# A change to a kernel

A Trainium2 kernel in Tile for eight cores. Each change is traced through the code before it is run; then its result is given, and at the end why.

## The inputs

From the reference program:

~~~python
kernel_name = 'mk_flamingo_gated_d1_seqx_r4_3ae2ac'
~~~

The reference program's inputs, by name, type and shape, before any split over the cores:

~~~text
x: bfloat16 [8, 512, 256]
ctx_1024: bfloat16 [8, 512, 256]
g_xattn: bfloat16 [1]
g_ffn: bfloat16 [1]
L0_xattn_Wq: bfloat16 [256, 256]
L0_xattn_bq: bfloat16 [256]
L0_xattn_Wk: bfloat16 [256, 256]
L0_xattn_bk: bfloat16 [256]
L0_xattn_Wv: bfloat16 [256, 256]
L0_xattn_bv: bfloat16 [256]
L0_xattn_Wo: bfloat16 [256, 256]
L0_xattn_bo: bfloat16 [256]
L0_ffn_clip_x: bfloat16 [1]
L0_ffn_clip_down: bfloat16 [1]
L0_ffn_w_gate: bfloat16 [704, 256]
L0_ffn_w_up: bfloat16 [704, 256]
L0_ffn_w_down: bfloat16 [256, 704]
~~~

## The kernel

This version passes the check below.

~~~python
import contextlib
import ml_dtypes
import numpy as np
import concourse.bass as bass
import concourse.tile as tile
from concourse import mybir
from concourse.libnrt import CoreAddress, get_dma_mask_from_physical, logical_to_physical_core_id
F32 = mybir.dt.float32
BF16 = mybir.dt.bfloat16
F16 = mybir.dt.float16
I8 = mybir.dt.int8
ALU = mybir.AluOpType
ACT = mybir.ActivationFunctionType
AX = mybir.AxisListType
ENG = mybir.EngineType
MAGIC = 12582912.0
C16 = 1536.0
ALL = ("core_a", "core_b", "hbm")
GRP = [list(range(8))]
def input_shard_spec():
    return {"x": (None, ALL, None), "ctx_1024": (None, ALL, None)}
def kernel(tc, ins, outs):
    nc = tc.nc
    out = outs[0]
    x, ctx = ins["x"], ins["ctx_1024"]
    V, S, G, T = nc.vector, nc.scalar, nc.gpsimd, nc.tensor
    cm = np.zeros((128, 132), np.float32)
    p = np.arange(128)
    cm[:, :128] = np.eye(128)
    cm[:, 128] = (p % 32) < 16
    cm[:, 129] = (p % 32) >= 16
    cm[:, 130] = -cm[:, 129]
    cdram = nc.inline_tensor(cm)
    bdram = nc.inline_tensor(np.eye(128).astype(ml_dtypes.bfloat16))
    es = contextlib.ExitStack()
    with es:
        cp = es.enter_context(tc.sbuf_pool(name="const", bufs=1))
        wp = es.enter_context(tc.sbuf_pool(name="work", bufs=1))
        ps = es.enter_context(tc.psum_pool(name="ps", bufs=1))
        psc_ctx = tc.psum_pool(name="psc", bufs=1)
        psc = psc_ctx.__enter__()
        cx = cp.tile([128, 4, 256], BF16, name="cx")
        xt = cp.tile([128, 4, 256], BF16, name="xt")
        identb = cp.tile([128, 128], BF16, name="identb")
        cst = cp.tile([128, 132], F32, name="cst")
        w_sb = {n: cp.tile([128, 2, 256], BF16, name="w" + n) for n in ("Wq", "Wk", "Wv", "Wo")}
        def ld_w(eng, n):
            eng.dma_start(out=w_sb[n][:], in_=ins["L0_xattn_" + n][:, :].rearrange("(c p) n -> p c n", p=128))
        nc.sync.dma_start(out=cx[:], in_=ctx[:, :, :].flatten().rearrange("(t p d) -> p t d", p=128, d=256))
        nc.scalar.dma_start(out=identb[:], in_=bdram[:])
        ld_w(nc.sync, "Wk")
        nc.sync.dma_start(out=xt[:], in_=x[:, :, :].flatten().rearrange("(t p d) -> p t d", p=128, d=256))
        nc.sync.dma_start(out=cst[:], in_=cdram[:])
        ld_w(nc.sync, "Wq")
        ld_w(nc.sync, "Wv")
        wgu = cp.tile([128, 2, 6, 256], BF16, name="wgu")
        wd = cp.tile([128, 2, 704], BF16, name="wd")
        for i, n in enumerate(("L0_ffn_w_gate", "L0_ffn_w_up")):
            nc.sync.dma_start(out=wgu[:, i, 0:5, :], in_=ins[n][0:640, :].rearrange("(c p) d -> p c d", p=128))
            nc.sync.dma_start(out=wgu[0:64, i, 5, :], in_=ins[n][640:704, :])
        nc.sync.dma_start(out=wd[:], in_=ins["L0_ffn_w_down"][:, :].rearrange("(c p) i -> p c i", p=128))
        ld_w(nc.sync, "Wo")
        bq3 = cp.tile([1, 2, 256], BF16, name="bq3")
        nc.scalar.dma_start(out=bq3[:, 1, :], in_=ins["L0_xattn_bk"][:].unsqueeze(0))
        nc.scalar.dma_start(out=bq3[:, 0, :], in_=ins["L0_xattn_bq"][:].unsqueeze(0))
        bo = cp.tile([128, 256], BF16, name="bo")
        bvb = cp.tile([128, 256], BF16, name="bvb")
        sc4 = cp.tile([128, 4], BF16, name="sc4")
        identf = cst[:, :128]
        identh = cp.tile([128, 128], F16, name="identh")
        one1 = cp.tile([1, 128], BF16, name="one1")
        tbf = cp.tile([128, 256], F32, name="tbf")
        tbh = cp.tile([128, 2, 256], F16, name="tbh")
        th512 = cp.tile([128, 1], F32, name="th512")
        ones16 = cp.tile([128, 1], F16, name="ones16")
        negc = cp.tile([128, 1], F32, name="negc")
        mhalf = cp.tile([128, 4], F32, name="mhalf")
        c16 = cp.tile([128, 1], F32, name="c16")
        dummy = cp.tile([128, 1], F32, name="dummy")
        Qbd = wp.tile([128, 4, 8, 4, 64], F16, name="Qbd")
        wkd = cp.tile([128, 2, 16, 2, 16], BF16, name="wkd")
        wqd = cp.tile([128, 2, 16, 2, 16], BF16, name="wqd")
        bqkd = cp.tile([1, 2, 16, 2, 16], BF16, name="bqkd")
        bqkf = cp.tile([128, 2, 4], F32, name="bqkf")
        front = wp.tile([128, 8192], F16, name="front", tag="E3")
        mKA = front[:, 0:1024].rearrange("p (i k q b) -> p i k q b", i=16, k=2, q=4)
        mKB = front[:, 1024:2048].rearrange("p (i k q b) -> p i k q b", i=16, k=2, q=4)
        xnT = front[:, 2048:4096].rearrange("p (a c t) -> p a c t", a=2, c=2)
        mV = front[0:64, 4096:6144].rearrange("p (b d) -> p b d", b=8)
        KA = wp.tile([128, 8, 16, 2, 4, 8], F16, name="KA")
        KB = wp.tile([128, 8, 16, 2, 4, 8], F16, name="KB")
        Vs = wp.tile([128, 4, 8, 256], F16, name="Vs")
        def dup_w(dst, n, eng):
            for d in range(2):
                eng.tensor_copy(out=dst[:, :, :, d, :], in_=w_sb[n][:].rearrange("p c (h d) -> p c h d", d=16))
        with tc.manual_schedule(engines={ENG.PE, ENG.Activation, ENG.DVE, ENG.Pool}):
            wz = cp.tile([128, 512], BF16, name="wz")
            def warm(n, tag="m"):
                pw = (ps if tag == "m" else psc).tile([128, 512], F32, name="pw", tag=tag, bufs=4 if tag == "m" else 2)
                for _ in range(n):
                    T.matmul(pw[:], lhsT=wz[:, 0:128], rhs=wz[:], start=True, stop=True)
            V.memset(wz[:], 0.0)
            G.memset(negc[:], -3.0)
            G.memset(one1[:], 1.0)
            G.memset(ones16[:], 1.0)
            S.activation(out=dummy[:], in_=negc[:], func=ACT.Exp)
            V.memset(Qbd[:, 0:3], 0.0)
            nc.gpsimd.dma_start(out=bvb[:], in_=ins["L0_xattn_bv"][:].partition_broadcast(128))
            for i, n in enumerate(("g_xattn", "g_ffn", "L0_ffn_clip_x", "L0_ffn_clip_down")):
                nc.gpsimd.dma_start(out=sc4[:, i:i + 1], in_=ins[n][:].partition_broadcast(128))
            nc.gpsimd.dma_start(out=bo[:], in_=ins["L0_xattn_bo"][:].partition_broadcast(128))
            G.memset(mhalf[:], -0.5)
            G.memset(Qbd[:, 3], 0.0)
            G.memset(c16[:], C16)
            warm(7)
            cT = wp.tile([128, 2, 512], BF16, name="cT")
            ptc = []
            for dc in range(2):
                pt = ps.tile([128, 512], BF16, name="ptc", tag="m", bufs=4)
                for t in range(4):
                    T.transpose(pt[:, t * 128:(t + 1) * 128], cx[:, t, dc * 128:(dc + 1) * 128], identb[:])
                ptc.append(pt)
            dup_w(wkd, "Wk", V)
            S.copy(out=cT[:, 0], in_=ptc[0][:])
            V.tensor_copy(out=cT[:, 1], in_=ptc[1][:])
            for d in range(2):
                V.tensor_copy(out=bqkd[:, :, :, d, :], in_=bq3[:, 0:2].rearrange("p c (h d) -> p c h d", d=16))
            pb0 = psc.tile([128, 2, 4], F32, name="pb0", tag="sc", bufs=2)
            for i in range(2):
                for qd in range(4):
                    T.matmul(pb0[:, i, qd:qd + 1], lhsT=bqkd[:, i, qd * 4:qd * 4 + 4].rearrange("p a b c -> p (a b c)"), rhs=one1[:, 0:1], start=True, stop=True)
            V.tensor_copy(out=bqkf[:], in_=pb0[:])
            st1 = wp.tile([128, 4, 6], F32, name="st1")
            mv = wp.tile([128, 4, 2], F32, name="mv1")
            ve1 = wp.tile([128, 4], F32, name="ve1")
            rs = wp.tile([128, 4], F32, name="rs1")
            for t in range(4):
                V.bn_stats(out=st1[:, t, :], in_=xt[:, t, :])
            for t in range(4):
                V.bn_aggr(out=mv[:, t, :], in_=st1[:, t, :])
            V.tensor_scalar(out=ve1[:], in0=mv[:, :, 1], scalar1=1e-5, scalar2=None, op0=ALU.add)
            for t in range(4):
                G.tensor_tensor(out=rs[:, t:t + 1], in0=ve1[:, t:t + 1], in1=mhalf[:, t:t + 1], op=ALU.pow)
            bqs = cp.tile([128, 4], F32, name="bqs")
            for qd in range(4):
                pk = ps.tile([128, 8, 2, 2, 16], F32, name="pk", tag="m", bufs=4)
                for dc in range(2):
                    T.matmul(pk[:], lhsT=wkd[:, dc, qd * 4:qd * 4 + 4].rearrange("p a b c -> p (a b c)"), rhs=cT[:, dc, :], start=dc == 0, stop=dc == 1)
                for kp, m_ in enumerate((mKA, mKB)):
                    S.activation(out=m_[:, :, :, qd, :].rearrange("p i k b -> p b k i"), in_=pk[:, :, kp], func=ACT.Identity, bias=bqkf[:, 1, qd:qd + 1])
            V.tensor_scalar(out=bqs[:], in0=bqkf[:, 0, :], scalar1=0.25, scalar2=None, op0=ALU.mult)
            ccm = tc.collective(replica_groups=GRP, shared_outs=[KA[:], KB[:], Vs[:]], sems=3)
            cc = ccm.__enter__()
            flat = "p r i k q b -> p r (i k q b)"
            for K_, m_, sem in ((KA, mKA, cc.sems[0]), (KB, mKB, cc.sems[1])):
                inc = cc.remote_dma_broadcast_einops(K_[:].rearrange(flat), m_.rearrange("p i k q b -> p (i k q b)"), remote_sem=sem, repeat="R p f -> S p R f")
                cc.wait_inc(sem, inc, acquire=[K_[:]])
            xn = wp.tile([128, 4, 256], F32, name="xn")
            for t in range(4):
                V.tensor_scalar(out=xn[:, t, :], in0=xt[:, t, :], scalar1=mv[:, t, 0:1], scalar2=rs[:, t:t + 1],
                                op0=ALU.subtract, op1=ALU.mult)
            dup_w(wqd, "Wq", G)
            warm(3)
            pts = [ps.tile([128, 512], F32, name="pt", tag="m", bufs=4) for dc in range(2)]
            for t in range(4):
                for dc in range(2):
                    T.transpose(pts[dc][:, t * 128:(t + 1) * 128], xn[:, t, dc * 128:(dc + 1) * 128], identf)
            for dc in range(2):
                S.copy(out=xnT[:, 0, dc, :], in_=pts[dc][:])
                V.tensor_tensor(out=xnT[:, 1, dc, :], in0=pts[dc][:], in1=xnT[:, 0, dc, :], op=ALU.subtract)
            warm(2)
            V.tensor_copy(out=identh[:], in_=identf)
            th = cp.tile([128, 4], F32, name="th")
            S.activation(out=th[:, 0:2], in_=sc4[:, 0:2], func=ACT.Tanh)
            S.activation(out=th[:, 2:4], in_=sc4[:, 2:4], func=ACT.Tanh, scale=0.5)
            pqs = []
            for qd in range(4):
                pq = ps.tile([128, 512], F32, name="pq", tag="m", bufs=4)
                n = 0
                for hl in range(2):
                    for dc in range(2):
                        T.matmul(pq[:], lhsT=wqd[:, dc, qd * 4:qd * 4 + 4].rearrange("p a b c -> p (a b c)"), rhs=xnT[:, hl, dc, :], start=n == 0, stop=n == 3)
                        n += 1
                pqs.append(pq)
            def q1(qd):
                qh = front[:, 6144 + 512 * (qd % 2):6656 + 512 * (qd % 2)]
                tq_ = wp.tile([128, 512], F32, name="qt", tag="qf", bufs=2)
                S.activation(out=qh, in_=pqs[qd][:], func=ACT.Identity, scale=0.25, bias=bqs[:, qd:qd + 1])
                G.tensor_scalar(out=tq_[:], in0=qh, scalar1=cst[:, 130:131], scalar2=bqs[:, qd:qd + 1], op0=ALU.mult, op1=ALU.add)
                return tq_
            def q2(qd, tq_):
                qs = front[:, 7168 + 512 * (qd % 2):7680 + 512 * (qd % 2)]
                V.scalar_tensor_tensor(out=qs, in0=pqs[qd][:], scalar=0.25, in1=tq_[:], op0=ALU.mult, op1=ALU.add)
                for hh in range(4):
                    o = Qbd[32 * hh:32 * hh + 32, qd, :, hh, :]
                    i_ = qs[32 * hh:32 * hh + 32, :].rearrange("p (b q) -> p b q", b=8)
                    if hh == 3:
                        S.copy(out=o, in_=i_)
                    else:
                        (G if hh == 2 else V).tensor_copy(out=o, in_=i_)
            t0_ = q1(0)
            t1_ = q1(1)
            q2(0, t0_)
            t0_ = q1(2)
            q2(1, t1_)
            t1_ = q1(3)
            q2(2, t0_)
            q2(3, t1_)
            def vproj(i):
                pv = ps.tile([128, 256], F32, name="pv", tag="m", bufs=4)
                for dc in range(2):
                    T.matmul(pv[:], lhsT=cT[:, dc, i * 128:i * 128 + 128], rhs=w_sb["Wv"][:, dc, :], start=dc == 0, stop=dc == 1)
                for j in range(2):
                    V.tensor_tensor(out=mV[:, 2 * i + j, :], in0=pv[64 * j:64 * j + 64, :], in1=bvb[64 * j:64 * j + 64, :], op=ALU.add)
            def vsend():
                inc = 0
                for kc in range(4):
                    inc += cc.remote_dma_broadcast_einops(Vs[:, kc].rearrange("p b d -> p (b d)"), mV[kc * 16:kc * 16 + 16].rearrange("p b d -> p (b d)"),
                                                          remote_sem=cc.sems[2], repeat="R p f -> S (R p) f")
                cc.wait_inc(cc.sems[2], inc, acquire=[Vs[:]])
                ccm.__exit__(None, None, None)
            V.tensor_scalar(out=th512[:], in0=th[:, 0:1], scalar1=512.0, scalar2=None, op0=ALU.mult)
            sg = cp.tile([128, 2], F32, name="sg")
            V.tensor_scalar(out=sg[:], in0=th[:, 2:4], scalar1=1.0, scalar2=0.5 / 127.0, op0=ALU.add, op1=ALU.mult)
            nsg = cp.tile([128, 1], F32, name="nsg")
            V.tensor_scalar(out=nsg[:], in0=sg[:, 0:1], scalar1=-1.0, scalar2=None, op0=ALU.mult)
            def kview(kc, qd, b):
                return (KA, KB)[kc // 2][:, :, :, kc % 2, qd, b].rearrange("p r i -> p (r i)")
            E = [wp.tile([128, 8, 1024], F16, name=f"E{kc}") for kc in range(4)]
            rr = wp.tile([128, 4, 64], F32, name="rr")
            rb = wp.tile([128, 4, 1, 64], F16, name="rb")
            am = wp.tile([128, 14], F32, name="am")
            ainv = wp.tile([128, 14], F32, name="ainv")
            wo_par = cp.tile([128, 2, 2, 256], BF16, name="wo_par")
            pS = {}
            def scores(s):
                kc, b = divmod(s, 8)
                pe = psc.tile([128, 1024], F32, name="pe", tag="sc", bufs=2)
                for qd in range(4):
                    if s == 0:
                        warm(4 if qd < 2 else 3)
                    T.matmul(pe[:, qd * 256:(qd + 1) * 256], lhsT=kview(kc, qd, b),
                             rhs=Qbd[:, qd, b].rearrange("p a q -> p (a q)"), start=True, stop=True)
                w = 512 if s == 31 else 1024
                for o in range(0, 1024, w):
                    S.activation(out=E[kc][:, b, o:o + w], in_=pe[:, o:o + w], func=ACT.Exp, bias=negc[:])
            def pre(eng, kc, b):
                pp = wp.tile([128, 1024], F16, name="pp", bufs=2)
                eng.tensor_tensor(out=pp[:], in0=E[kc][:, b], in1=E[kc][:, b + 1], op=ALU.add)
                return pp[:]
            def sums(kc, src, first=False, last=False):
                if first:
                    pS[kc] = ps.tile([128, 64], F32, name="pS", tag="m", bufs=4)
                for g in range(16):
                    T.matmul(pS[kc][:], lhsT=identh[:], rhs=src[:, g * 64:(g + 1) * 64], start=first and g == 0, stop=last and g == 15)
            po2 = {}
            def av(kc, b):
                if b // 2 not in po2:
                    po2[b // 2] = ps.tile([128, 2, 2, 2, 64], F32, name="po", tag="m", bufs=4)
                po = po2[b // 2]
                for half in range(2):
                    for j in range(4):
                        hp = half * 4 + j
                        T.matmul(po[32 * j:32 * j + 32, half, :, b % 2, :], lhsT=Vs[:, kc, b, 32 * hp:32 * hp + 32],
                                 rhs=E[kc][:, b, hp * 128:hp * 128 + 128],
                                 start=kc == 0 and b % 2 == 0 and half == 0,
                                 stop=kc == 3 and b % 2 == 1 and half == 1, tile_position=(0, 32 * j))
            def recips(kc):
                V.reciprocal(out=rr[:, kc], in_=pS[kc][:])
                V.tensor_scalar(out=rb[:, kc, 0, :], in0=rr[:, kc], scalar1=th512[:], scalar2=None, op0=ALU.mult)
            def mult(eng, kc, b):
                ev = E[kc][:, b].rearrange("p (g q) -> p g q", q=64)
                eng.tensor_tensor(out=ev, in0=ev, in1=rb[:, kc].to_broadcast([128, 16, 64]), op=ALU.mult)
            okh = wp.tile([128, 4, 64], F16, name="okh")
            cnt = wp.tile([128, 2], F16, name="cnt")
            okn = wp.tile([1, 1], mybir.dt.int32, name="okn")
            def guard(k0, k1):
                V.tensor_scalar(out=okh[:, k0:k1], in0=rr[:, k0:k1], scalar1=1.0 / 6.0e4, scalar2=None, op0=ALU.is_ge)
                V.scalar_tensor_tensor(out=okh[:, k0:k1], in0=rr[:, k0:k1], scalar=50.0, in1=okh[:, k0:k1], op0=ALU.is_le, op1=ALU.mult,
                                       accum_out=cnt[:, k0 // 3:k0 // 3 + 1])
            def wquant(i, c):
                if i < 2:
                    tq = wp.tile([128, 256], F16, name="tq", bufs=2)
                    src, sc = wgu[:, i, c, :], ainv[:, i * 6 + c:i * 6 + c + 1]
                else:
                    tq = wp.tile([128, 704], F16, name="tq2")
                    src, sc = wd[:, c, :], ainv[:, 12 + c:13 + c]
                G.tensor_scalar(out=tq[:], in0=src, scalar1=sc, scalar2=C16, op0=ALU.mult, op1=ALU.add)
                G.tensor_scalar(out=src, in0=tq[:], scalar1=1.0, scalar2=-C16, op0=ALU.mult, op1=ALU.add)
            def bias_prep():
                G.tensor_scalar(out=tbf[:], in0=bo[:], scalar1=th[:, 0:1], scalar2=0.0, op0=ALU.mult, op1=ALU.add)
                G.tensor_copy(out=tbh[:, 0, :], in_=tbf[:])
                G.tensor_tensor(out=tbh[:, 1, :], in0=tbf[:], in1=tbh[:, 0, :], op=ALU.subtract)
            wjobs = [(i, c) for i in range(2) for c in range(6)] + [(2, 0), (2, 1)]
            pend = {}
            EARLY = {18: (0, 0), 20: (0, 2), 23: (1, 0), 26: (1, 2), 28: (2, 0), 31: (2, 2)}
            G.memset(wgu[64:128, :, 5, :], 0.0)
            for s in range(32):
                kc, b = divmod(s, 8)
                scores(s)
                if s < 4:
                    vproj(s)
                if b in (5, 6):
                    sums(kc, pend[kc, 2 * b - 10], first=b == 5)
                elif kc and b == 0:
                    sums(kc - 1, pend[kc - 1, 4])
                elif kc and b == 1:
                    sums(kc - 1, pend[kc - 1, 6], last=True)
                if s in (0, 5, 12):
                    i0, i1, w_ = {0: (0, 6, wgu[:, 0]), 5: (6, 12, wgu[:, 1]), 12: (12, 14, wd[:])}[s]
                    V.tensor_reduce(out=am[:, i0:i1], in_=w_, axis=AX.X, op=ALU.max, apply_absolute_value=True)
                    V.tensor_scalar(out=am[:, i0:i1], in0=am[:, i0:i1], scalar1=1e-30, scalar2=1.0 / 127.0, op0=ALU.max, op1=ALU.mult)
                    V.reciprocal(out=ainv[:, i0:i1], in_=am[:, i0:i1])
                elif s == 7:
                    for par in range(2):
                        V.tensor_scalar(out=wo_par[:, par], in0=w_sb["Wo"][:], scalar1=cst[:, 128 + par:129 + par], scalar2=None, op0=ALU.mult)
                if kc and b == 0:
                    pend[kc - 1, 6] = pre(V, kc - 1, 6)
                if b == 4:
                    pend[kc, 2] = pre(V, kc, 2)
                if b == 6:
                    pend[kc, 4] = pre(V, kc, 4)
                if kc and b == 2:
                    recips(kc - 1)
                if 10 <= s < 18:
                    mult(V, 0, s - 10)
                elif 18 <= s < 24:
                    mult(V, 1, s - 18)
                elif 26 <= s < 32:
                    mult(V, 2, s - 26)
                if s == 29:
                    guard(0, 3)
                if s in EARLY:
                    kc_, b_ = EARLY[s]
                    av(kc_, b_)
                    av(kc_, b_ + 1)
                if s == 0:
                    bias_prep()
                if s == 4:
                    vsend()
                if b == 2:
                    pend[kc, 0] = pre(G, kc, 0)
                elif s in (19, 21):
                    mult(G, 1, 6 + (s == 21))
                elif s in (27, 29):
                    mult(G, 2, 6 + (s == 29))
                elif wjobs and s >= 3:
                    wquant(*wjobs.pop(0))
            assert not wjobs, wjobs
            wguT = wp.tile([128, 2, 2, 640], BF16, name="wguT")
            wmix = wp.tile([128, 2, 2, 64], BF16, name="wmix")
            wdT = wp.tile([128, 6, 256], BF16, name="wdT")
            def wguT_make(i):
                for dc in range(2):
                    pt = ps1.tile([128, 1024], BF16, name="ptw", tag="s1", bufs=4)
                    for c in range(6):
                        T.transpose(pt[:, c * 128:(c + 1) * 128], wgu[:, i, c, dc * 128:(dc + 1) * 128], identb[:])
                    (V.tensor_copy if dc else S.copy)(out=wguT[:, i, dc], in_=pt[:, 0:640])
                    (V.tensor_copy if dc else S.copy)(out=wmix[:, dc, i], in_=pt[:, 640:704])
            def wdT_make(ic):
                n = 128 if ic < 5 else 64
                pt = ps.tile([128, 256], BF16, name="ptd", tag="m", bufs=4)
                for c in range(2):
                    T.transpose(pt[:n, c * 128:(c + 1) * 128], wd[:, c, ic * 128:ic * 128 + n], identb[:])
                S.copy(out=wdT[:n, ic, :], in_=pt[:n, :])
            sums(3, pend[3, 4])
            sums(3, E[3][:, 6])
            sums(3, E[3][:, 7], last=True)
            recips(3)
            guard(3, 4)
            mult(V, 3, 0)
            mult(G, 3, 2)
            rest = [(kc, b) for b in range(4, 8) for kc in range(3)]
            for a_ in rest:
                av(*a_)
            pf = psc.tile([1, 1], F32, name="pf", tag="sc", bufs=2)
            for i in range(2):
                T.matmul(pf[:], lhsT=cnt[:, i:i + 1], rhs=ones16[:], start=i == 0, stop=i == 1)
            S.copy(out=okn[:], in_=pf[:])
            mult(V, 3, 1)
            NB = 3
            warm(3, "sc")
            OT = wp.tile([128, 2, 4, 2, 2, 128], F16, name="OT")
            xc = wp.tile([128, 4, 256], F32, name="xc")
            x1 = xc
            xn2 = wp.tile([128, 4, 256], F32, name="xn2", tag="xn")
            mxr = wp.tile([128, 4], F32, name="mxr")
            mx4 = wp.tile([128, 4], F32, name="mx4")
            st2 = wp.tile([128, 4, 6], F32, name="st2")
            mv2 = wp.tile([128, 4, 2], F32, name="mv2")
            ve2 = wp.tile([128, 4], F32, name="ve2")
            rs2 = wp.tile([128, 4], F32, name="rs2")
            py = {}
            px2 = {}
            def exact_softmax():
                mx5 = wp.tile([128, 5, 64], F32, name="mx5", tag="cT")
                mxp = mx5[:, 4]
                sd = xn2
                def rescore(kc, b):
                    pe = psc.tile([128, 1024], F32, name="pe", tag="sc", bufs=2)
                    for qd in range(4):
                        T.matmul(pe[:, qd * 256:(qd + 1) * 256],
                                 lhsT=(KA, KB)[kc // 2][:, :, :, kc % 2, qd, bass.ds(b, 1)].rearrange("p r i o -> p (r i o)"),
                                 rhs=Qbd[:, qd, bass.ds(b, 1)].rearrange("p o a q -> p (o a q)"), start=True, stop=True)
                    return pe
                V.memset(mx5[:], -3.0e38)
                with tc.For_i(0, 16, hint_engines=()) as i_:
                        b = i_ % 8
                        for kc in range(4):
                            pe = rescore(kc, b)
                            V.tensor_reduce(out=mxp, in_=pe[:].rearrange("p (g q) -> p q g", q=64), axis=AX.X, op=ALU.max)
                            V.tensor_tensor(out=mx5[:, kc], in0=mx5[:, kc], in1=mxp, op=ALU.max)
                            V.tensor_tensor(out=sd[:].rearrange("p t (g q) -> p (t g) q", q=64), in0=pe[:].rearrange("p (g q) -> p g q", q=64),
                                            in1=mx5[:, kc].unsqueeze(1).to_broadcast([128, 16, 64]), op=ALU.subtract)
                            S.activation(out=E[kc][:, bass.ds(b, 1)].rearrange("p o f -> p (o f)"), in_=sd[:].rearrange("p t d -> p (t d)"), func=ACT.Exp)
                for kc in range(4):
                    V.tensor_reduce(out=mxp, in_=E[kc][:].rearrange("p b (g q) -> p q b g", q=64), axis=AX.XY, op=ALU.add)
                    V.reciprocal(out=rr[:, kc], in_=mxp)
                    V.tensor_scalar(out=rb[:, kc, 0, :], in0=rr[:, kc], scalar1=th512[:], scalar2=None, op0=ALU.mult)
                    nb = 8 if kc < 3 else NB
                    e_ = E[kc][:, 0:nb].rearrange("p b (g q) -> p (b g) q", q=64)
                    V.tensor_tensor(out=e_, in0=e_, in1=rb[:, kc].to_broadcast([128, nb * 16, 64]), op=ALU.mult)
                osb = KA[:].rearrange("p r i k q b -> p (r i k q b)").bitcast(F32)[:, 0:2048].rearrange("p (b h r q) -> p b h r q", b=8, h=2, r=2)
                with tc.For_i(0, 8, hint_engines=()) as b:
                    pd = psc.tile([128, 2, 512], F32, name="pe", tag="sc", bufs=2)
                    for half in range(2):
                        for kc in range(3):
                            T.matmul(pd[:, half, :], lhsT=Vs[:, kc, bass.ds(b, 1), half * 128:half * 128 + 128].rearrange("p o d -> p (o d)"),
                                     rhs=E[kc][:, bass.ds(b, 1), half * 512:half * 512 + 512].rearrange("p o f -> p (o f)"), start=kc == 0, stop=kc == 2)
                        for j in range(4):
                            V.tensor_copy(out=osb[32 * j:32 * j + 32, bass.ds(b, 1), half].rearrange("p o r q -> p (o r q)"), in_=pd[32 * j:32 * j + 32, half, j * 128:j * 128 + 128])
                for bp in range(4):
                    for half in range(2):
                        V.tensor_copy(out=po2[bp][:, half].rearrange("p r b q -> p b r q"), in_=osb[:, 2 * bp:2 * bp + 2, half])
            flag = nc.values_load(okn[:])
            with tc.If(flag < 128 * 256):
                exact_softmax()
            psc_ctx.__exit__(None, None, None)
            ps1 = es.enter_context(tc.psum_pool(name="ps1", bufs=1, reuse_waits="tile"))
            def pin(bp):
                return po2[bp][:].rearrange("p h r b q -> p (h r b q)")
            def ohl(hl, bp):
                return OT[:, hl, bp].rearrange("p h r q -> p (h r q)")
            def o_hi(bp):
                S.activation(out=ohl(0, bp), in_=pin(bp), func=ACT.Copy, scale=1.0 / 512)
            def o_lo(bp):
                V.scalar_tensor_tensor(out=ohl(1, bp), in0=pin(bp), scalar=1.0 / 512, in1=ohl(0, bp), op0=ALU.mult, op1=ALU.subtract)
            def wo_pre(bp):
                py[bp] = ps1.tile([128, 256], F32, name="py", tag="s1", bufs=4)[:]
                T.matmul(py[bp], lhsT=identb[:], rhs=xt[:, bp, :], start=True, stop=False)
                for hl in range(2):
                    T.matmul(py[bp], lhsT=identh[:], rhs=tbh[:, hl, :], start=False, stop=False)
            def wo(bp):
                for hl in range(2):
                    for half in range(2):
                        for par in range(2):
                            T.matmul(py[bp], lhsT=OT[:, hl, bp, half, par, :], rhs=wo_par[:, par, half, :],
                                     start=False, stop=hl + half + par == 3)
            def ln2a(t):
                V.bn_stats(out=st2[:, t, :], in_=py[t])
                V.bn_aggr(out=mv2[:, t, :], in_=st2[:, t, :])
                V.tensor_scalar(out=ve2[:, t:t + 1], in0=mv2[:, t, 1:2], scalar1=1e-5, scalar2=None, op0=ALU.add)
                G.tensor_tensor(out=rs2[:, t:t + 1], in0=ve2[:, t:t + 1], in1=mhalf[:, t:t + 1], op=ALU.pow)
                S.activation(out=xc[:, t, :], in_=py[t], func=ACT.Identity, scale=-1.0, bias=mv2[:, t, 0:1])
            def ln2b(t):
                V.tensor_reduce(out=mxr[:, t:t + 1], in_=xc[:, t, :], axis=AX.X, op=ALU.max, apply_absolute_value=True)
            def ln2c(t):
                G.tensor_scalar(out=xn2[:, t, :], in0=xc[:, t, :], scalar1=rs2[:, t:t + 1], scalar2=0.0, op0=ALU.mult, op1=ALU.add)
                for dc in range(2):
                    if t == 0:
                        px2[dc] = ps.tile([128, 512], F32, name="px2", tag="m", bufs=4)
                    T.transpose(px2[dc][:, t * 128:(t + 1) * 128], xn2[:, t, dc * 128:(dc + 1) * 128], identf)
            for b in range(NB, 7):
                mult(V, 3, b)
            mult(G, 3, 7)
            wo_pre(0)
            wo_pre(1)
            for bp in range(4):
                av(3, 2 * bp)
                av(3, 2 * bp + 1)
                o_hi(bp)
                o_lo(bp)
            wo_pre(2)
            wo(0)
            wo_pre(3)
            wo(1)
            ln2a(0)
            wo(2)
            ln2a(1)
            ln2b(0)
            wo(3)
            ln2a(2)
            ln2b(1)
            ln2c(0)
            ln2c(1)
            ln2a(3)
            ln2b(2)
            ln2b(3)
            V.tensor_tensor(out=mx4[:], in0=mxr[:], in1=rs2[:], op=ALU.mult)
            wguT_make(0)
            def allmax(part, n, nm):
                g8 = wp.tile([128, 8, n], F32, name="g8" + nm)
                with tc.collective(replica_groups=GRP, shared_outs=[g8[:]], sems=1) as cc:
                    (recv,) = cc.sems
                    inc = cc.remote_dma_broadcast_einops(g8[:], part, remote_sem=recv, repeat="R p f -> S p R f")
                    if nm == "x":
                        during_x()
                    cc.wait_inc(recv, inc, acquire=[g8[:]])
                m1 = wp.tile([128, 1], F32, name="m1" + nm)
                V.tensor_reduce(out=m1[:], in_=g8[:].rearrange("p r f -> p (r f)"), axis=AX.X, op=ALU.max)
                pm = ps.tile([128, 128], F32, name="pm" + nm, tag="m", bufs=4)
                T.matmul(pm[:], lhsT=m1[:].to_broadcast([128, 128]), rhs=identf, start=True, stop=True)
                m2 = wp.tile([128, 1], F32, name="m2" + nm)
                V.tensor_reduce(out=m2[:], in_=pm[:], axis=AX.X, op=ALU.max)
                return m2
            def during_x():
                ln2c(2)
                ln2c(3)
                wguT_make(1)
                S.activation(out=dummy[:], in_=negc[:], func=ACT.Silu)
                warm(2)
            gx = allmax(mx4[:], 4, "x")
            for t in range(4):
                G.tensor_scalar(out=xc[:, t, :], in0=xc[:, t, :], scalar1=-1.0, scalar2=mv2[:, t, 0:1], op0=ALU.mult, op1=ALU.add)
            eva = wp.tile([128, 4, 8, 256], BF16, name="eva", tag="KA")
            ev = [eva[:, t] for t in range(4)]
            G.memset(eva[:].rearrange("p t r d -> p (t r d)").bitcast(F32), 0.0)
            sx = wp.tile([128, 1], F32, name="sx")
            V.tensor_scalar(out=sx[:], in0=gx[:], scalar1=1e-30, scalar2=nsg[:], op0=ALU.max, op1=ALU.mult)
            isx = wp.tile([128, 1], F32, name="isx")
            V.reciprocal(out=isx[:], in_=sx[:])
            xq = [wp.tile([128, 512], F16, name=f"xq{dc}") for dc in range(2)]
            xq8 = wp.tile([128, 2, 512], I8, name="xq8", tag="E0")
            warm(4)
            V.tensor_scalar(out=xq8[:, 0], in0=px2[0][:], scalar1=isx[:], scalar2=None, op0=ALU.mult)
            S.activation(out=xq8[:, 1], in_=px2[1][:], func=ACT.Copy, scale=isx[:])
            for dc in range(2):
                V.tensor_copy(out=xq[dc][:], in_=xq8[:, dc])
            sgu = wp.tile([128, 12], F32, name="sgu")
            V.tensor_scalar(out=sgu[:], in0=am[:, 0:12], scalar1=sx[:], scalar2=-1.0, op0=ALU.mult, op1=ALU.mult)
            h = wp.tile([128, 6, 512], F32, name="h", tag="E1")
            hm = wp.tile([128, 6], F32, name="hm")
            G.memset(hm[:], 0.0)
            G.memset(h[64:128, 5, :], 0.0)
            swdB = wp.tile([128, 256], F32, name="swdB")
            for ic in range(6):
                pl, tg = (ps1, "s1") if ic % 2 == 0 else (ps, "m")
                pg = [pl.tile([128, 512], F32, name="pg", tag=tg, bufs=4)[:] for _ in range(2 if ic < 5 else 1)]
                for i in range(len(pg)):
                    for dc in range(2):
                        w_ = wguT[:, i, dc, ic * 128:ic * 128 + 128] if ic < 5 else wmix[:, dc].rearrange("p i c -> p (i c)")
                        T.matmul(pg[i], lhsT=w_, rhs=xq[dc][:], start=dc == 0, stop=dc == 1)
                n = 128 if ic < 5 else 64
                up = pg[1] if ic < 5 else pg[0][64:128]
                sl = wp.tile([128, 512], F32, name="sl", tag="qf", bufs=2)
                S.activation(out=sl[:n], in_=pg[0][:n, :], func=ACT.Silu, scale=sgu[:n, ic:ic + 1])
                if ic in (0, 2):
                    us = wp.tile([128, 512], F32, name="us", tag="pp", bufs=2)
                    S.activation(out=us[:], in_=up, func=ACT.Copy, scale=sgu[:, 6 + ic:7 + ic])
                    G.tensor_tensor(out=h[:, ic, :], in0=us[:], in1=sl[:], op=ALU.mult)
                else:
                    V.scalar_tensor_tensor(out=h[:n, ic, :], in0=up, scalar=sgu[:n, 6 + ic:7 + ic], in1=sl[:n],
                                           op0=ALU.mult, op1=ALU.mult)
                for k in {1: (1, 0), 3: (3, 2), 4: (4,), 5: (5,)}.get(ic, ()):
                    m = 128 if k < 5 else 64
                    V.tensor_reduce(out=hm[:m, k:k + 1], in_=h[:m, k, :], axis=AX.X, op=ALU.max, apply_absolute_value=True)
            pb = ps.tile([128, 256], F32, name="pb", tag="m", bufs=4)
            for c in range(2):
                T.matmul(pb[:, c * 128:(c + 1) * 128], lhsT=am[:, 12 + c:13 + c].to_broadcast([128, 128]), rhs=identf, start=True, stop=True)
            V.tensor_scalar(out=swdB[:], in0=pb[:], scalar1=th[:, 1:2], scalar2=None, op0=ALU.mult)
            for ic in range(6):
                wdT_make(ic)
            gh = allmax(hm[:], 6, "h")
            warm(5)
            sh = wp.tile([128, 1], F32, name="sh")
            V.tensor_scalar(out=sh[:], in0=gh[:], scalar1=1e-30, scalar2=sg[:, 1:2], op0=ALU.max, op1=ALU.mult)
            ish = wp.tile([128, 1], F32, name="ish")
            V.reciprocal(out=ish[:], in_=sh[:])
            mine = [wp.tile([128, 256], BF16, name=f"mine{t}", tag=("tq2", "cT", "xq0", "xq1")[t]) for t in range(4)]
            hqa = wp.tile([128, 4, 6, 128], F16, name="hqa", tag="E2")
            hq8 = wp.tile([128, 4, 6, 128], I8, name="hq8", tag="E3")
            def hq1(t):
                hv = h[:, :, t * 128:(t + 1) * 128]
                if t in (0, 2):
                    V.tensor_scalar(out=hq8[:, t], in0=hv, scalar1=ish[:], scalar2=None, op0=ALU.mult)
                else:
                    S.activation(out=hq8[:, t], in_=hv, func=ACT.Copy, scale=ish[:])
            def hq2(t):
                V.tensor_copy(out=hqa[:, t], in_=hq8[:, t])
                pd = ps.tile([128, 256], F32, name="pd", tag="m", bufs=4)
                for ic in range(6):
                    n = 128 if ic < 5 else 64
                    T.matmul(pd[:], lhsT=hqa[:n, t, ic, :], rhs=wdT[:n, ic, :], start=ic == 0, stop=ic == 5)
                return pd
            def fin(t, pd):
                td = wp.tile([128, 256], F32, name="td", bufs=2)
                V.scalar_tensor_tensor(out=td[:], in0=pd[:], scalar=sh[:], in1=swdB[:], op0=ALU.mult, op1=ALU.mult)
                V.tensor_tensor(out=mine[t][:], in0=td[:], in1=x1[:, t, :], op=ALU.add)
            pds = {}
            hq1(1)
            hq1(3)
            hq1(0)
            pds[0] = hq2(0)
            hq1(2)
            pds[1] = hq2(1)
            pds[2] = hq2(2)
            fin(0, pds[0])
            pds[3] = hq2(3)
            fin(1, pds[1])
            fin(2, pds[2])
            fin(3, pds[3])
        with tc.collective(replica_groups=GRP, shared_outs=[eva[:]], sems=4) as cc:
            for arm in tc.SwitchCoreId([ENG.Pool], n=128):
                rank = arm.logical % 8
                phys = [logical_to_physical_core_id(arm.logical - rank + r, arm.node_id_4) for r in range(8)]
                root = CoreAddress.from_physical(phys[0])
                if True:
                    mask = get_dma_mask_from_physical(int(arm) % 128, phys[0])
                    for t in range(4):
                        cc.remote_dma(ev[t][:, rank, :], mine[t][:], remote_sem=cc.sems[t], pid=root.pnc, routing_id=root.rid, dma_engine_mask=mask)
                if not rank:
                    cc.wait_entry_barrier(synchronizes=[eva[:]])
                    inc = sum(bin(get_dma_mask_from_physical(phys[r], phys[0])).count("1") for r in range(8))
                    for t in range(4):
                        cc.wait_inc(cc.sems[t], inc, acquire=[ev[t]])
        ov = out[:, :, :].rearrange("(t c) (r q) d -> c t q r d", c=2, r=8)
        for t in range(4):
            for c in range(2):
                eng = nc.sync if c else nc.scalar
                eng.dma_start(out=ov[c, t], in_=ev[t][64 * c:64 * c + 64, :, :])
~~~

## The check

Each version is built for the chip and then run in the instruction-level simulator with its race detector on. The run must end, and the outputs must be finite and agree with the reference within bounds. A version can fail by a data race, a semaphore race, a deadlock, NaN or inf, wrong values, a read of memory that it has not written, or a refusal by the build. The simulator fills memory that was never written with NaN and refuses most reads of bytes that still belong to an earlier tile. Tile gives a tile its slot at its first write; tiles of one tag take their slots in the order in which the code first writes them, while other ready work may be reordered; a deadlock over slots is found when the kernel is built.

## Change 1, to the kernel above

~~~diff
--- before.py
+++ after.py
@@ -222,8 +222,10 @@
             V.tensor_scalar(out=th512[:], in0=th[:, 0:1], scalar1=512.0, scalar2=None, op0=ALU.mult)
             sg = cp.tile([128, 2], F32, name="sg")
             V.tensor_scalar(out=sg[:], in0=th[:, 2:4], scalar1=1.0, scalar2=0.5 / 127.0, op0=ALU.add, op1=ALU.mult)
-            nsg = cp.tile([128, 1], F32, name="nsg")
-            V.tensor_scalar(out=nsg[:], in0=sg[:, 0:1], scalar1=-1.0, scalar2=None, op0=ALU.mult)
+            idx_ = cp.tile([128, 128], F32, name="idx_")
+            idh_ = cp.tile([128, 128], F32, name="idh_")
+            V.tensor_scalar(out=idx_[:], in0=identf, scalar1=sg[:, 0:1], scalar2=-1.0, op0=ALU.mult, op1=ALU.mult)
+            V.tensor_scalar(out=idh_[:], in0=identf, scalar1=sg[:, 1:2], scalar2=None, op0=ALU.mult)
             def kview(kc, qd, b):
                 return (KA, KB)[kc // 2][:, :, :, kc % 2, qd, b].rearrange("p r i -> p (r i)")
             E = [wp.tile([128, 8, 1024], F16, name=f"E{kc}") for kc in range(4)]
@@ -496,7 +498,7 @@
             ln2a(3)
             ln2b(2)
             ln2b(3)
-            V.tensor_tensor(out=mx4[:], in0=mxr[:], in1=rs2[:], op=ALU.mult)
+            V.scalar_tensor_tensor(out=mx4[:], in0=mxr[:], scalar=1e-30, in1=rs2[:], op0=ALU.max, op1=ALU.mult)
             wguT_make(0)
             def allmax(part, n, nm):
                 g8 = wp.tile([128, 8, n], F32, name="g8" + nm)
@@ -509,9 +511,9 @@
                 m1 = wp.tile([128, 1], F32, name="m1" + nm)
                 V.tensor_reduce(out=m1[:], in_=g8[:].rearrange("p r f -> p (r f)"), axis=AX.X, op=ALU.max)
                 pm = ps.tile([128, 128], F32, name="pm" + nm, tag="m", bufs=4)
-                T.matmul(pm[:], lhsT=m1[:].to_broadcast([128, 128]), rhs=identf, start=True, stop=True)
+                T.matmul(pm[:], lhsT=m1[:].to_broadcast([128, 128]), rhs=(idx_ if nm == "x" else idh_)[:], start=True, stop=True)
                 m2 = wp.tile([128, 1], F32, name="m2" + nm)
-                V.tensor_reduce(out=m2[:], in_=pm[:], axis=AX.X, op=ALU.max)
+                V.tensor_reduce(out=m2[:], in_=pm[:], axis=AX.X, op=ALU.min if nm == "x" else ALU.max)
                 return m2
             def during_x():
                 ln2c(2)
@@ -519,14 +521,12 @@
                 wguT_make(1)
                 S.activation(out=dummy[:], in_=negc[:], func=ACT.Silu)
                 warm(2)
-            gx = allmax(mx4[:], 4, "x")
+            sx = allmax(mx4[:], 4, "x")
             for t in range(4):
                 G.tensor_scalar(out=xc[:, t, :], in0=xc[:, t, :], scalar1=-1.0, scalar2=mv2[:, t, 0:1], op0=ALU.mult, op1=ALU.add)
             eva = wp.tile([128, 4, 8, 256], BF16, name="eva", tag="KA")
             ev = [eva[:, t] for t in range(4)]
             G.memset(eva[:].rearrange("p t r d -> p (t r d)").bitcast(F32), 0.0)
-            sx = wp.tile([128, 1], F32, name="sx")
-            V.tensor_scalar(out=sx[:], in0=gx[:], scalar1=1e-30, scalar2=nsg[:], op0=ALU.max, op1=ALU.mult)
             isx = wp.tile([128, 1], F32, name="isx")
             V.reciprocal(out=isx[:], in_=sx[:])
             xq = [wp.tile([128, 512], F16, name=f"xq{dc}") for dc in range(2)]
@@ -540,7 +540,7 @@
             V.tensor_scalar(out=sgu[:], in0=am[:, 0:12], scalar1=sx[:], scalar2=-1.0, op0=ALU.mult, op1=ALU.mult)
             h = wp.tile([128, 6, 512], F32, name="h", tag="E1")
             hm = wp.tile([128, 6], F32, name="hm")
-            G.memset(hm[:], 0.0)
+            G.memset(hm[:], 1e-30)
             G.memset(h[64:128, 5, :], 0.0)
             swdB = wp.tile([128, 256], F32, name="swdB")
             for ic in range(6):
@@ -570,43 +570,48 @@
             V.tensor_scalar(out=swdB[:], in0=pb[:], scalar1=th[:, 1:2], scalar2=None, op0=ALU.mult)
             for ic in range(6):
                 wdT_make(ic)
-            gh = allmax(hm[:], 6, "h")
-            warm(5)
-            sh = wp.tile([128, 1], F32, name="sh")
-            V.tensor_scalar(out=sh[:], in0=gh[:], scalar1=1e-30, scalar2=sg[:, 1:2], op0=ALU.max, op1=ALU.mult)
+            warm(8)
+            sh = allmax(hm[:], 6, "h")
+            warm(3)
             ish = wp.tile([128, 1], F32, name="ish")
             V.reciprocal(out=ish[:], in_=sh[:])
             mine = [wp.tile([128, 256], BF16, name=f"mine{t}", tag=("tq2", "cT", "xq0", "xq1")[t]) for t in range(4)]
             hqa = wp.tile([128, 4, 6, 128], F16, name="hqa", tag="E2")
             hq8 = wp.tile([128, 4, 6, 128], I8, name="hq8", tag="E3")
-            def hq1(t):
-                hv = h[:, :, t * 128:(t + 1) * 128]
-                if t in (0, 2):
-                    V.tensor_scalar(out=hq8[:, t], in0=hv, scalar1=ish[:], scalar2=None, op0=ALU.mult)
+            def q8(eng, t, i0=0, i1=6):
+                hv = h[:, i0:i1, t * 128:(t + 1) * 128]
+                if eng is S:
+                    S.activation(out=hq8[:, t, i0:i1], in_=hv, func=ACT.Copy, scale=ish[:])
                 else:
-                    S.activation(out=hq8[:, t], in_=hv, func=ACT.Copy, scale=ish[:])
-            def hq2(t):
-                V.tensor_copy(out=hqa[:, t], in_=hq8[:, t])
-                pd = ps.tile([128, 256], F32, name="pd", tag="m", bufs=4)
+                    eng.tensor_scalar(out=hq8[:, t, i0:i1], in0=hv, scalar1=ish[:], scalar2=None, op0=ALU.mult)
+            def c8(eng, t, i0=0, i1=6):
+                (S.copy if eng is S else eng.tensor_copy)(out=hqa[:, t, i0:i1], in_=hq8[:, t, i0:i1])
+            def ffn2(t):
+                pds[t] = pd = ps.tile([128, 256], F32, name="pd", tag="m", bufs=4)
                 for ic in range(6):
                     n = 128 if ic < 5 else 64
                     T.matmul(pd[:], lhsT=hqa[:n, t, ic, :], rhs=wdT[:n, ic, :], start=ic == 0, stop=ic == 5)
-                return pd
             def fin(t, pd):
                 td = wp.tile([128, 256], F32, name="td", bufs=2)
                 V.scalar_tensor_tensor(out=td[:], in0=pd[:], scalar=sh[:], in1=swdB[:], op0=ALU.mult, op1=ALU.mult)
                 V.tensor_tensor(out=mine[t][:], in0=td[:], in1=x1[:, t, :], op=ALU.add)
             pds = {}
-            hq1(1)
-            hq1(3)
-            hq1(0)
-            pds[0] = hq2(0)
-            hq1(2)
-            pds[1] = hq2(1)
-            pds[2] = hq2(2)
+            q8(V, 0, 0, 3)
+            q8(S, 0, 3, 6)
+            c8(V, 0, 0, 3)
+            c8(V, 0, 3, 6)
+            ffn2(0)
+            q8(S, 1)
+            q8(S, 3)
+            q8(V, 2)
+            c8(G, 1)
+            ffn2(1)
             fin(0, pds[0])
-            pds[3] = hq2(3)
+            c8(V, 2)
+            c8(S, 3)
+            ffn2(2)
             fin(1, pds[1])
+            ffn2(3)
             fin(2, pds[2])
             fin(3, pds[3])
         with tc.collective(replica_groups=GRP, shared_outs=[eva[:]], sems=4) as cc:
@@ -614,17 +619,20 @@
                 rank = arm.logical % 8
                 phys = [logical_to_physical_core_id(arm.logical - rank + r, arm.node_id_4) for r in range(8)]
                 root = CoreAddress.from_physical(phys[0])
-                if True:
+                if rank:
                     mask = get_dma_mask_from_physical(int(arm) % 128, phys[0])
                     for t in range(4):
                         cc.remote_dma(ev[t][:, rank, :], mine[t][:], remote_sem=cc.sems[t], pid=root.pnc, routing_id=root.rid, dma_engine_mask=mask)
                 if not rank:
                     cc.wait_entry_barrier(synchronizes=[eva[:]])
-                    inc = sum(bin(get_dma_mask_from_physical(phys[r], phys[0])).count("1") for r in range(8))
+                    inc = sum(bin(get_dma_mask_from_physical(phys[r], phys[0])).count("1") for r in range(1, 8))
                     for t in range(4):
                         cc.wait_inc(cc.sems[t], inc, acquire=[ev[t]])
+        for t in range(4):
+            for c in range(2):
+                (nc.sync if c else nc.scalar).dma_start(out=out[2 * t + c, 0:64, :], in_=mine[t][64 * c:64 * c + 64, :])
         ov = out[:, :, :].rearrange("(t c) (r q) d -> c t q r d", c=2, r=8)
         for t in range(4):
             for c in range(2):
                 eng = nc.sync if c else nc.scalar
-                eng.dma_start(out=ov[c, t], in_=ev[t][64 * c:64 * c + 64, :, :])
+                eng.dma_start(out=ov[c, t][:, 1:8, :], in_=ev[t][64 * c:64 * c + 64, 1:8, :])
~~~

### Trace

1. Hunks in order.
 - `nsg` goes; const tiles `idx_` and `idh_` (F32 [128,128]) come, built by V from `identf` and `sg`.
 - `mx4` becomes max(mxr, 1e-30)·rs2.
 - `allmax` takes `idx_` or `idh_` as `rhs`, and reduces with min for "x".
 - `sx` and `sh` are now `allmax`'s `m2`; their tiles and clamps go.
 - `hm` is memset to 1e-30.
 - `warm(5)` becomes `warm(8)` before and `warm(3)` after the second `allmax` (tag "m").
 - `hq1`/`hq2` become `q8`/`c8`/`ffn2`, spread over V, S and G, on tags E3, E2 and "m".
 - Rank 0 stops sending to itself; `inc` sums r = 1..7.
 - `out` rows 0:64 of each batch come from `mine`; `ev` supplies r = 1..7.

2. SBUF space. The printed tiles, padded to 32 bytes, come to about 32,160 bytes in const. In work, eight 16,384-byte blocks (Qbd, E0 to E3, KA, KB, Vs) give 131,072, and the rest about 46,240. The old total is near 209,470. The new tiles add 1,024; `nsg`, `sx` and `sh` return 96. The new total is about 210,400 against about 208 KiB (which the Trainium skill's SBUF page gives as usable). About 2.5 KiB remains, so it fits.

3. Who writes `idx_`? `V.tensor_scalar(out=idx_[:], in0=identf, scalar1=sg[:, 0:1], scalar2=-1.0, ...)` follows the write of `sg` on V, and `identf` is loaded by the `cst` DMA. Both are fp32 SBUF operands, with one pointer scalar and one immediate. `idh_` uses `sg[:, 1:2]`. The same-engine read of `sg` is a true dependency, and a tracked one. Both tiles are written well before `allmax`.

4. Is the sign of `sx` kept? `sg` is (tanh+1)·0.5/127, positive for ordinary clip values. The matmul gives pm[m,n] = Σk m1[k]·idx_[k,n] = −m1[n]·sg0. The min over n is −sg0·max(m1). The old value was max(gx,1e-30)·(−sg0), which is the same. `isx` stays negative, matching `xc = mean − y`; `sgu` multiplies by −1 again. For "h", the max over n gives sg1·max, as before. The off-diagonal terms are finite times 0. `sg[:, 0:1]` sits on each partition k, and the clip is broadcast to all partitions, so the diagonal is uniform.

5. Can a zero reach a reciprocal? `mx4` is at least 1e-30·rs2 with rs2 = (var+1e-5)^−0.5, normal in fp32. For `hm`, reductions overwrite columns 0..4 wholly and column 5 for rows 0..63. `hm[64:128, 5]` keeps 1e-30, so the global max stays at least 1e-30 even if all of h is zero. Then sh is about 1e-30·sigmoid/127, near 1e-33, still normal. The clamps were moved, not lost.

6. Is every element of `hm` and `h` ordered? `G.memset(hm[:], 1e-30)` stands where the 0.0 memset stood, ahead of the V reductions. `h[64:128, 5, :]` is zeroed by G, and rows 0..63 of block 5 come from the `[:n]` product. Thus `q8(S, 0, 3, 6)` reads blocks 3, 4 and 5 fully written.

7. Quantise and convert, by tile t.
 - t=0: V writes hq8[0, 0:3], S writes hq8[0, 3:6]; V copies both halves.
 - t=1: S writes, G copies.
 - t=2: V writes, V copies.
 - t=3: S writes, S copies.
 Every hqa[t] has all six blocks before `ffn2(t)`, and `rhs=wdT[:n, ic, :]` with n = 64 for ic = 5 touches only written rows. `c8(G, 1)` is SBUF int8 to SBUF fp16, no PSUM, legal for GpSimd. `S.copy` and `V.tensor_copy` convert likewise. Integers up to 127 are exact in fp16.

8. Could the engine orders cycle? S: q8(0b), q8(1), q8(3), c8(3). V: q8(0a), c8(0a), c8(0b), q8(2), fin0, c8(2), fin1, fin2, fin3. PE: ffn2 0, 1, 2, 3. fin0 waits on ffn2(0), which waits on c8(0b), earlier on V. ffn2(1) waits on G, which waits on S. ffn2(2) waits on c8(2), after fin0 but before fin1. ffn2(3) waits on S alone. No edge points back.

9. PSUM slots of tag "m" (4). First writes run ptd2..ptd5, pw(8), pmh, pw(3), pd0..pd3. pw takes ptd2's slot, pmh ptd3's, the second pw ptd4's, pd0 ptd5's; pd1 takes the first pw's, pd2 pmh's, pd3 the second pw's. Each earlier tile has its readers (S copies or the `m2` reduce) ahead of the `fin` calls. All four pd tiles can live at once. `pds = {}` is set before `ffn2` is first called, so the closure resolves.

10. Do several engines writing hq8 or hqa break slot reuse? Tag E3 held E[3], last read by PE in `av(3, ...)`; E2 held E[2]. Both reads precede `wo`, the first `allmax` and all of FFN1 in the dataflow. `ish`, which every q8 needs, depends on the second `allmax`, so no late E reader can overlap even on G or S.

11. Final gather. Rank 0's arm issues no `remote_dma`, and `cc.wait_entry_barrier(synchronizes=[eva[:]])` is still there. For each t the root expects one mask popcount from each of phys[1..7]; ranks 1..7 send with masks from that same function. Seven senders, seven terms: the count agrees, and removing the r = 0 term matches removing its sender. Non-root ranks still send and call no `wait_inc`.

12. Is row block 0 right? `ov` maps batch 2t+c, position r·64+q. Row block r = 0 is `out[2 * t + c, 0:64, :]`, fed by `mine[t][64c:64c+64]`, whose partition p means c·64+q. Last trip: t = 3, c = 1 gives out[7, 0:64] from partitions 64..127. On the root, `mine` is exactly what it used to send itself. Shapes are [64,256] on both sides, BF16, so the HWDGE queues carry no cast. The DRAM ranges of r = 0 and r = 1..7 are disjoint.

13. What do other ranks now emit? Formerly zeros from `eva`; now their own `mine` in rows 0:64 and zeros elsewhere. Those zeros already differed from the result on the seven non-roots, so a per-core comparison could not have passed; the root's output is the one that counts. The values are finite.

14. Does the local DMA of `mine` race? `fin(t)` on V is its only writer, and the remote send only reads it. The slots (tq2, cT, xq0, xq1) get no later tile. The ordinary tracked read-after-write covers it.

15. Weighing: no fault follows from the printed lines. The riskiest new access is the root's direct read of `mine` joined to the shortened semaphore count; `for r in range(1, 8)` against `if rank:` closes the count, and the dependency on `fin` closes the read. The remaining doubt is the tight SBUF total and how outputs of non-root ranks are treated. The forecast is a pass.

Verdict before the run: it passes the check (chance of passing: 85 in 100).

### Result

The version passed the check.

## Why change 1 passed

A near version read memory that it had not written, or went out of bounds:

~~~text
concourse.bass_interp.WorkerFailure: Worker process crashed during simulation: 1 (exit code 1), 2 (exit code 1), 3 (exit code 1), 4 (exit code 1), 5 (exit code 1), 6 (exit code 1), 7 (exit code 1), 8 (exit code 1)
Worker 1 raised ValueError: mine0_1672: access pattern [[16384, 2], [1, 16384]] at element offset 0, with 2-byte elements, spans bytes [0, 32768) of each partition, counted from the tensor's first byte there, but the tensor's bytes there are [0, 512). On trn2 a run past the end does not wrap into the next partition: it lands on whatever is allocated after the tensor in the same one. Keep the access inside the tensor, or allocate one tensor that covers the whole range
[cut]
~~~

From that version to this one:

~~~diff
--- before.py
+++ after.py
@@ -630,5 +630,6 @@
                         cc.wait_inc(cc.sems[t], inc, acquire=[ev[t]])
         for t in range(4):
-            nc.sync.dma_start(out=out[2 * t:2 * t + 2, 0:64, :], in_=mine[t][:].rearrange("(c q) d -> c q d", c=2))
+            for c in range(2):
+                (nc.sync if c else nc.scalar).dma_start(out=out[2 * t + c, 0:64, :], in_=mine[t][64 * c:64 * c + 64, :])
         ov = out[:, :, :].rearrange("(t c) (r q) d -> c t q r d", c=2, r=8)
         for t in range(4):
~~~

The easiest place to break is the new local store of row block 0. `mine[t]` is a [128, 256] BF16 tile, so each partition holds 512 bytes, and the two batches sit on partitions 0–63 and 64–127.

The near version stored both halves in one DMA through `mine[t][:].rearrange("(c q) d -> c q d", c=2)`. That view does not keep the partitions in dim 0. Its message shows [[16384, 2], [1, 16384]]. The step 16384 is 64 rows of 256 elements, and the contiguous run of 16384 elements would lie inside one partition, 32768 bytes against 512. The simulator refused it.

The message says that a run past the end does not wrap into the next partition. The Trainium skill's DMA page gives the rule behind it: the partition is taken from dim 0 only, and later steps move along that same partition.

This version loops over `c` and slices `mine[t][64 * c:64 * c + 64, :]`. Dim 0 is then 64 partitions and the run is 256 elements, matching `out[2 * t + c, 0:64, :]`. Sending the halves from two queues is not what cures it.

The gather also holds: `if rank:` removes the root's own send, and `for r in range(1, 8)` removes the same term from `inc`.

The trace in hindsight. Step 4's "the same" leaves out the clamp, which now floors `mx4` at 1e-30·rs2 where it used to floor `gx` at 1e-30. Step 12 decided the case, by placing `mine[t][64c:64c+64]` on 64 partitions against a [64,256] output block. It did not state the rule behind it, that partitions come from dim 0 alone, so the danger of the one-DMA form was not named. Step 11's count is right: seven senders and seven terms. Step 2's sum recounts to 209,472 bytes before and 210,400 after, which leaves about 2,400 below about 212,800.

The result settles both doubts of step 15, the SBUF space and the outputs of non-root ranks. Step 13 reached the second by inference, since the comparison across cores is not printed. A simulator pass says nothing about the chip, which is not run.

To carry over. When a change stores part of an SBUF tile by DMA, check that the partitions stay in dim 0 of the SBUF side; to split a 128-partition tile into two batches, use one slice and one DMA per half, or do the blocking on the DRAM side, not a rearrange that splits the partition axis.
